# A change to a kernel

A Trainium2 kernel in raw Bass for eight cores. Each change is traced through the code before it is run; then its result is given, and at the end why.

## The inputs

From the reference program:

~~~python
kernel_name = 'mk_seq_postln_d1_jaxref_1024_330853'
def setup_inputs(seed: int = 0):
    np.random.seed(seed)
    _w = jnp.asarray
    def _L0_attn_setup():
        import jax, jax.numpy as jnp
        import numpy as np
        B, N, D_MODEL, H = (4, 2048, 1024, 16)
        key = jax.random.key(seed)
        k1, k2, k3 = jax.random.split(key, 3)
        x = jax.random.normal(k1, (B, N, D_MODEL), dtype=jnp.float32)
        Wqkv = jax.random.normal(k2, (3 * D_MODEL, D_MODEL), dtype=jnp.float32) * 0.02
        bqkv = jnp.zeros((3 * D_MODEL,), dtype=jnp.float32)
        Wo = jax.random.normal(k3, (D_MODEL, D_MODEL), dtype=jnp.float32) * 0.02
        bo = jnp.zeros((D_MODEL,), dtype=jnp.float32)
        return {'x': x, 'Wqkv': Wqkv, 'bqkv': bqkv, 'Wo': Wo, 'bo': bo}
    _L0_attn_in = _L0_attn_setup()
    def _L0_ffn_setup():
        import jax, jax.numpy as jnp
        import numpy as np
        H = 1024
        DFF = 4096
        E_ROUTED = 7
        TOP_K = 2
        def _swiglu(flat, gate_w, up_w, down_w):
            g = flat @ gate_w.T
            up = flat @ up_w.T
            return jax.nn.silu(g) * up @ down_w.T
        key = jax.random.key(seed)
        ks = jax.random.split(key, 8)
        s = 0.02
        return {'x': jax.random.normal(ks[0], (4, 2048, H), jnp.float32), 'shared_up': jax.random.normal(ks[1], (DFF, H), jnp.float32) * s, 'shared_gate': jax.random.normal(ks[2], (DFF, H), jnp.float32) * s, 'shared_down': jax.random.normal(ks[3], (H, DFF), jnp.float32) * s, 'routed_up': jax.random.normal(ks[4], (E_ROUTED, DFF, H), jnp.float32) * s, 'routed_gate': jax.random.normal(ks[5], (E_ROUTED, DFF, H), jnp.float32) * s, 'routed_down': jax.random.normal(ks[6], (E_ROUTED, H, DFF), jnp.float32) * s, 'router_w': jax.random.normal(ks[7], (E_ROUTED, H), jnp.float32) * 0.02}
    _L0_ffn_in = _L0_ffn_setup()
    _d = {
        "L0_attn_x": _L0_attn_in["x"],
        "L0_attn_Wqkv": _L0_attn_in["Wqkv"],
        "L0_attn_bqkv": _L0_attn_in["bqkv"],
        "L0_attn_Wo": _L0_attn_in["Wo"],
        "L0_attn_bo": _L0_attn_in["bo"],
        "L0_ffn_shared_up": _L0_ffn_in["shared_up"],
        "L0_ffn_shared_gate": _L0_ffn_in["shared_gate"],
        "L0_ffn_shared_down": _L0_ffn_in["shared_down"],
        "L0_ffn_routed_up": _L0_ffn_in["routed_up"],
        "L0_ffn_routed_gate": _L0_ffn_in["routed_gate"],
        "L0_ffn_routed_down": _L0_ffn_in["routed_down"],
        "L0_ffn_router_w": _L0_ffn_in["router_w"],
    }
    _x0 = _d["L0_attn_x"]
    _d["L0_attn_x"] = jax.random.normal(jax.random.fold_in(jax.random.key(seed), 1), (4, 4096, 1024), dtype=_x0.dtype)
    del _x0
    return _d
~~~

## The kernel

This version passes the check below. Parts that the changes do not touch are left out, as marked.

~~~python
import numpy as np
import concourse.bass as bass
import concourse.mybir as mybir
from concourse.bass_utils import run_bass_kernel_spmd
F32 = mybir.dt.float32
BF16 = mybir.dt.bfloat16
I32 = mybir.dt.int32
AF = mybir.ActivationFunctionType
ALU = mybir.AluOpType
AX = mybir.AxisListType
B, N, D = 4, 4096, 1024
DFF, NEXP = 4096, 7
TOK = 2048
KC = 8
PAIRS = 8
KT = 32
# ... lines 17 to 22 stand in the diff
CHF = 256
ROW = 3 * KC * CHF
RING = 8
X1N = 12
BLK = 2 * TILES
ITER = PAIRS * QCN * KT
ESN = 4
CONVN = 3
CONV_A = 14
MAIN = [(kind, c) for c in range(8) for kind in (("V", "K", "Q") if c < 4 else ("V", "K"))]
KQ = [m for m in MAIN if m[0] != "V"]
GROUPS = []
for m in MAIN:
    GROUPS.append(m)
    if m in KQ[2:]:
        GROUPS.append(("B", KQ.index(m) - 2))
# ... lines 39 to 45 left out
def build_nc():
    nc = bass.Bass("TRN2", target_bir_lowering=False)
    xt_in = nc.dram_tensor("xt_in", [128, 8, KC, 512], F32, kind="ExternalInput").ap()
    xq = nc.dram_tensor("xq", [TOK, D], F32, kind="ExternalInput").ap()
    wqkv_t = nc.dram_tensor("wqkv_t", [128, PAIRS, 3, KC, 128], F32, kind="ExternalInput").ap()
    wo_t = nc.dram_tensor("wo_t", [128, KC * D], F32, kind="ExternalInput").ap()
    bq_c = nc.dram_tensor("bq_c", [128, 8], F32, kind="ExternalInput").ap()
    bk_c = nc.dram_tensor("bk_c", [128, 8], F32, kind="ExternalInput").ap()
    bo_row = nc.dram_tensor("bo_row", [1, D], F32, kind="ExternalInput").ap()
    bv_row = nc.dram_tensor("bv_row", [1, D], F32, kind="ExternalInput").ap()
    ident32 = nc.dram_tensor("ident32", [128, 128], F32, kind="ExternalInput").ap()
    upper = nc.dram_tensor("upper", [128, 128], F32, kind="ExternalInput").ap()
    grid = nc.dram_tensor("grid", [128, 80], F32, kind="ExternalInput").ap()
    sgt = nc.dram_tensor("sgt", [128, KC, DFF], F32, kind="ExternalInput").ap()
    sut = nc.dram_tensor("sut", [128, KC, DFF], F32, kind="ExternalInput").ap()
    sdt = nc.dram_tensor("sdt", [128, 32, D], F32, kind="ExternalInput").ap()
    wtab = nc.dram_tensor("wtab", [NEXP * NCH * 128, ROW], F32, kind="ExternalInput").ap()
    rw_t = nc.dram_tensor("rw_t", [128, KC, 7], F32, kind="ExternalInput").ap()
    out = nc.dram_tensor("out", [TOK, D], F32, kind="ExternalOutput").ap()
# ... lines 65 to 70 stand in the diff
    bq_s = al("bq_s", [128, 8], F32)
    bk_s = al("bk_s", [128, 8], F32)
    ones_m = al("ones_m", [128, 128], BF16)
    ones_f = al("ones_f", [128, 16], F32)
    upp_s = al("upp_s", [128, 128], BF16)
    grid_s = al("grid_s", [128, 80], F32)
# ... lines 77 to 80 left out
    bob_s = al("bob_s", [128, D], F32)
    bst = al("bst", [128, 2, 12], F32)
    mv = al("mv", [128, NT, 2], F32)
    lnv = al("lnv", [128, NT], F32)
    rstd = al("rstd", [128, NT], F32)
    vecs = al("vecs", [128, 12, NT], F32)
    tok_i = al("tok_i", [128, NT], I32)
    zero_i = al("zero_i", [128, BLK], I32)
    slot_i = al("slot_i", [128, 2, NT], I32)
# ... lines 90 to 93 left out
    widx = al("widx", [128, TILES * NCH], I32)
    esm = al("esm", [128, 4, 8], F32)
    nc.sbuf_base = (nc.sbuf_base + 63) // 64 * 64
    r0 = nc.sbuf_base
    attnT = al("attnT", [128, PAIRS, TOK], BF16)
    xT = al("xT", [128, 8, KC, 512], BF16)
    r0_end = nc.sbuf_base
    nc.sbuf_base = r0
    xg = al("xg", [128, 2, D], BF16)
# ... lines 103 to 105 left out
    y0 = nc.sbuf_base
    ystage = al("ystage", [128, 2, 2, D], F32)
    nc.sbuf_base = y0
    hbuf = al("hbuf", [128, 2, 4, 512], BF16)
    s1b = al("s1b", [128, 4, 512], BF16)
    nc.sbuf_base = r0
# ... lines 112 to 120 left out
    etile = al("etile", [128, TILES, 8], F32)
    eft = al("eft", [128, TILES], F32)
    mbf = al("mbf", [128, NT * 8], BF16)
    assert nc.sbuf_base <= y0
    nc.sbuf_base = r0 + 32768
    acc = al("acc", [128, NT, D], F32)
    assert nc.sbuf_base == r0_end
    a0 = r0_end
    nc.sbuf_base = a0
    wo_s = al("wo_s", [128, KC, D], BF16)
    b0 = nc.sbuf_base
    wg, wu, wd = [], [], []
    for i in range(2):
        wg.append(al(f"wg{i}", [128, KC, 512], BF16))
        wu.append(al(f"wu{i}", [128, KC, 512], BF16))
        wd.append(al(f"wd{i}", [128, 4, D], BF16))
    x1T_base = nc.sbuf_base
    nc.sbuf_base = b0 + 24576
    x1b = al("x1b", [128, X1N, D], BF16)
    assert nc.sbuf_base == x1T_base
    x1T = al("x1T", [128, KC, TOK], BF16)
    a_end = nc.sbuf_base
    assert a_end - a0 == RING * 2 * ROW and a_end <= nc.sbuf_top, (a_end, nc.sbuf_top)
# ... lines 144 to 151 stand in the diff
    q_p = al("q_p", [128, 2, TOK], BF16)
    wqkv_s = al("wqkv_s", [128, 2, 3, KC, 128], BF16)
    es = al("es", [128, ESN, 1024], BF16)
    sq = al("sq", [128, 4, QW], BF16)
    avs = al("avs", [128, 2, QW], F32)
    rcp = al("rcp", [128, QW], F32)
    bvb_s = al("bvb_s", [128, D], BF16)
    assert nc.sbuf_base <= a_end
    pz = nc.psum_base
    pb = [nc.alloc_psum_tensor(f"pb{i}", [128, 512], F32) for i in range(8)]
    nc.psum_base = pz
    pbh = [nc.alloc_psum_tensor(f"pbh{i}", [128, 1024], BF16) for i in range(8)]
# ... lines 164 to 168 left out
    sem = nc.alloc_semaphore
    x_in = [sem(f"x_in{i}") for i in range(8)]
    const_in, constb_in, const_set = sem("const_in"), sem("constb_in"), sem("const_set")
    bvb_in, bob_in = sem("bvb_in"), sem("bob_in")
    wqkv_in = [sem("wqkv_in0"), sem("wqkv_in1")]
    proj_done, proj_copied, sq_set, mx_set = sem("proj_done"), sem("proj_copied"), sem("sq_set"), sem("mx_set")
    mx_step, ln_step, nm_set = sem("mx_step"), sem("ln_step"), sem("nm_set")
    s_done, exp_done, av_done = sem("s_done"), sem("exp_done"), sem("av_done")
    avs_set, rcp_set, attn_set = sem("avs_set"), sem("rcp_set"), sem("attn_set")
    x1d_out = [sem("x1d_out0"), sem("x1d_out1")]
    conv_out = [sem(f"conv_out{i}") for i in range(CONVN)]
    res_in, res_set = sem("res_in"), sem("res_set")
    y_done, z_set, st_set, rstd_set, x1_set = (
        sem("y_done"), sem("z_set"), sem("st_set"), sem("rstd_set"), sem("x1_set"))
    bn_set, ln_set = sem("bn_set"), sem("ln_set")
    x1b_set, xt_done, x1T_set, lg_done = (
        sem("x1b_set"), sem("xt_done"), sem("x1T_set"), sem("lg_done"))
    rt_step, prb_set, rank_done, sort_step = sem("rt_step"), sem("prb_set"), sem("rank_done"), sem("sort_step")
    zero_set, list_out, list_in = sem("zero_set"), sem("list_out"), sem("list_in")
    wg_in, wu_in, wd_in = ([sem(f"{n}{i}") for i in range(2)] for n in ("wg_in", "wu_in", "wd_in"))
    g_done, u_done, silu_set, h_set = sem("g_done"), sem("u_done"), sem("silu_set"), sem("h_set")
    o_done, o_added = sem("o_done"), sem("o_added")
    ring_in = [sem(f"ring_in{i}") for i in range(RING)]
# ... lines 192 to 209 stand in the diff
            n = hp * NG + j
            bank = pb[6 + n % 2]
            if part == 0:
                if n >= 2:
                    t.wait_ge(proj_copied, n - 1)
                if kind == "B":
# ... lines 216 to 218 left out
            if kind == "B":
                mm = t.matmul(bank[:], ones_m[:], sq[:, c % 4, :], start=True, stop=True)
            elif kind == "V":
                for kc in range(KC):
                    mm = t.matmul(bank[:, part * 128:(part + 1) * 128], xT[:, c, kc, part * 128:(part + 1) * 128],
                                  wqkv_s[:, hp % 2, 2, kc, :], start=(kc == 0), stop=(kc == KC - 1))
            else:
                for kc in (2 * part, 2 * part + 1):
                    mm = t.matmul(bank[:], wqkv_s[:, hp % 2, 1 if kind == "K" else 0, kc, :], xT[:, c, kc, :],
                                  start=(kc == 0), stop=(kc == KC - 1))
            if kind == "B" or part == 3:
                mm.then_inc(proj_done, 1)
# ... lines 231 to 234 left out
        for it in range(ITER + 2):
            hp, qc, kt = it // (QCN * KT), it // KT % QCN, it % KT
            if it < ITER:
# ... lines 238 to 241 left out
                for h2 in range(2):
                    hs = slice(h2 * 64, h2 * 64 + 64)
# ... lines 244 to 246 left out
            if it >= 2:
# ... lines 248 to 254 left out
                t.matmul(pb[5][:], V_p[:, pa, ka, 64:192], es[:, ia % ESN, 512:1024],
# ... lines 256 to 264 left out
        for i in range(NT + 3):
            if i < NT:
                if i >= 2:
                    t.wait_ge(z_set, 2 * (i - 1))
                for half in range(2):
                    for kc in range(KC):
                        mm = t.matmul(pb[2 * (i % 2) + half][:], attnT[:, kc, i * 128:(i + 1) * 128],
                                      wo_s[:, kc, half * 512:(half + 1) * 512],
                                      start=(kc == 0), stop=(kc == KC - 1))
                    mm.then_inc(y_done, 1)
            if 2 <= i < NT + 2:
                j = i - 2
                t.wait_ge(x1b_set, j + 1)
                if j >= 2:
                    t.wait_ge(x1T_set, j - 1)
                for kc in range(KC):
                    mm = t.transpose(pbh[4 + j % 2][:, kc * 128:(kc + 1) * 128],
                                     x1b[:, j % X1N, kc * 128:(kc + 1) * 128], idbf[:])
                mm.then_inc(xt_done, 1)
            if i >= 3:
                j = i - 3
                t.wait_ge(x1T_set, j + 1)
                for kc in range(KC):
# ... lines 288 to 327 stand in the diff
                t.matmul(pb[7][:, 128:128 + NT * 8], ones_m[:], mbf[:], start=False, stop=True,
# ... lines 329 to 335 stand in the diff
            t.wait_ge(h_set, s - 1)
            for sub in range(2):
                for kc in range(KC):
                    mm = t.transpose(pbh[2 * sub + s % 2][:, kc * 128:(kc + 1) * 128],
                                     xg[:, sub, kc * 128:(kc + 1) * 128], idbf[:])
                mm.then_inc(g_done if sub == 0 else u_done, 1)
        def routed_down(k):
            tl, c = k // NCH, k % NCH
# ... lines 344 to 350 stand in the diff
            for fb in range(2):
                for sub in range(2):
                    for half in range(2):
                        mm = t.matmul(pb[4 + 2 * sub + half][:], hr[:, k % 2, fb, sub * 128:(sub + 1) * 128],
                                      ring[k % RING][:, 2 * KC * CHF + fb * D + half * 512:2 * KC * CHF + fb * D + half * 512 + 512],
                                      start=(c == 0 and fb == 0), stop=(c == NCH - 1 and fb == 1))
                        if c == NCH - 1 and fb == 1 and half == 1:
                            mm.then_inc(yt_done if sub == 0 else ck_done, 1)
            if c < NCH - 1:
                mm.then_inc(ck_done, 1)
        gathered_transpose(0)
        for k in range(NCK):
            tl, c = k // NCH, k % NCH
            if c == NCH - 1 and tl < TILES - 1:
                gathered_transpose(tl + 1)
            s = chunk_step(k)
            t.wait_ge(ring_in[k % RING], 16 * (k // RING + 1))
            t.wait_ge(h_set, s - 1)
            if c == 0:
                t.wait_ge(h_set, gather_step(tl) + 1)
            for part in range(2):
                for fb in range(2):
                    for kc in range(KC):
                        w0 = (part * KC + kc) * CHF + fb * 128
                        mm = t.matmul(pb[2 * part + s % 2][:, fb * 256:(fb + 1) * 256],
                                      ring[k % RING][:, w0:w0 + 128], xgT[:, tl % 2, kc, :],
                                      start=(kc == 0), stop=(kc == KC - 1))
                mm.then_inc(g_done if part == 0 else u_done, 1)
# ... lines 379 to 384 stand in the diff
        v.memset(ones_f[:], 1.0)
        v.memset(zero_i[:], 0).then_inc(zero_set, 1)
        v.memset(V_p[:, :, :, 64:128], 1.0).then_inc(const_set, 1)
        v.wait_ge(const_set, 1)
        v.wait_ge(const_in, 16 * 3)
        v.wait_ge(bvb_in, 16)
        v.tensor_copy(out=tok_i[:], in_=grid_s[:, g_tok:g_tok + NT]).then_inc(zero_set, 1)
        def evict_projection(hp, j):
            kind, c = GROUPS[j]
            n = hp * NG + j
            bank = pb[6 + n % 2]
# ... lines 396 to 399 left out
            if kind == "V":
                v.tensor_tensor(out=V_p[:, hp % 2, 4 * c:4 * c + 4, :].rearrange("p a (b d) -> p a b d", b=3)[:, :, 0:3:2, :],
# ... lines 402 to 404 left out
                                op=ALU.add).then_inc(proj_copied, 1)
            elif kind == "B":
# ... lines 407 to 411 left out
            else:
                b = KQ.index((kind, c))
                dst = (K_p if kind == "K" else q_p)[:, hp % 2, c * 512:(c + 1) * 512]
                bias = (bk_s if kind == "K" else bq_s)[:, hp:hp + 1]
                v.tensor_scalar(out=dst, in0=bank[:], scalar1=bias, scalar2=None, op0=ALU.add).then_inc(proj_copied, 1)
# ... lines 417 to 420 left out
                v.tensor_tensor(out=sq[:, b % 4, :], in0=dst, in1=dst, op=ALU.mult).then_inc(sq_set, 1)
        def bound(hp):
# ... lines 423 to 426 left out
            v.tensor_tensor(out=mh_s[:, 14:15], in0=mh_s[:, 12:13], in1=mh_s[:, 13:14],
                            op=ALU.mult).then_inc(mx_step, 1)
# ... lines 429 to 431 left out
            v.tensor_scalar(out=nm_s[:, hp % 2:hp % 2 + 1], in0=mh_s[:, 15:16], scalar1=-0.125, scalar2=None,
                            op0=ALU.mult).then_inc(nm_set, 1)
        def evict_attention(n):
# ... lines 435 to 438 left out
            v.tensor_copy(out=avs[:, 0, :], in_=pb[4][:]).then_inc(avs_set, 1)
            v.tensor_copy(out=avs[:, 1, :], in_=pb[5][:]).then_inc(avs_set, 1)
        def scale_attention(n, p):
# ... lines 442 to 446 left out
            if p == 7:
                v.wait_ge(rcp_set, 8 * n + 8)
                v.tensor_tensor(out=attnT[0:64, hp, qs], in0=avs[0:64, 0, :], in1=rcp[0:64, :],
                                op=ALU.mult).then_inc(attn_set, 1)
                v.tensor_tensor(out=attnT[64:128, hp, qs], in0=avs[64:128, 1, :], in1=rcp[64:128, :],
                                op=ALU.mult).then_inc(attn_set, 1)
# ... lines 453 to 469 left out
        def normalise(i):
            v.wait_ge(rstd_set, i + 1)
            v.tensor_scalar(out=acc[:, i, :], in0=acc[:, i, :], scalar1=mv[:, i, 0:1], scalar2=rstd[:, i:i + 1],
                            op0=ALU.subtract, op1=ALU.mult).then_inc(x1_set, 1)
        def evict_x1T(j):
            v.wait_ge(xt_done, j + 1)
            v.tensor_copy(out=x1T[:, :, j * 128:(j + 1) * 128],
                          in_=pbh[4 + j % 2][:].rearrange("p (a b) -> p a b", a=KC)).then_inc(x1T_set, 1)
        for i in range(NT + 3):
            if i < NT:
                v.wait_ge(res_set, i + 1)
                for half in range(2):
                    v.wait_ge(y_done, 2 * i + half + 1)
                    v.tensor_tensor(out=acc[:, i, half * 512:(half + 1) * 512],
                                    in0=acc[:, i, half * 512:(half + 1) * 512],
                                    in1=pb[2 * (i % 2) + half][:], op=ALU.add).then_inc(z_set, 1)
                v.wait_ge(z_set, 2 * i + 2)
# ... lines 487 to 489 left out
                v.bn_stats(out=bst[:, i % 2, 6:12], in_=acc[:, i, 512:1024]).then_inc(bn_set, 1)
                v.wait_ge(bn_set, i + 1)
                v.bn_aggr(out=mv[:, i, :], in_=bst[:, i % 2, :]).then_inc(st_set, 1)
# ... lines 493 to 515 left out
        v.tensor_tensor(out=P, in0=P, in1=vecb(2), op=ALU.mult).then_inc(rt_step, 1)
# ... lines 517 to 521 left out
        v.scalar_tensor_tensor(out=T1, in0=T1, scalar=-64.0, in1=iota64, op0=ALU.mult, op1=ALU.add).then_inc(sort_step, 1)
# ... lines 523 to 527 left out
        v.scalar_tensor_tensor(out=T2, in0=O1, scalar=-2.0, in1=P, op0=ALU.mult, op1=ALU.add).then_inc(rt_step, 1)
# ... lines 529 to 533 left out
        v.scalar_tensor_tensor(out=T1, in0=T1, scalar=-64.0, in1=iota64, op0=ALU.mult, op1=ALU.add).then_inc(sort_step, 1)
# ... lines 535 to 541 left out
        v.tensor_tensor(out=mbf[:].rearrange("p (a b) -> p a b", b=8)[:, :, 0:7], in0=O1, in1=O2,
                        op=ALU.add).then_inc(rt_step, 1)
        v.scalar_tensor_tensor(out=vec(7), in0=vec(3), scalar=1e-9, in1=vec(5), op0=ALU.add,
                               op1=ALU.add).then_inc(sort_step, 1)
# ... lines 546 to 548 left out
        v.tensor_tensor(out=vec(9), in0=vec(3), in1=vec(8), op=ALU.mult).then_inc(sort_step, 1)
        v.tensor_tensor(out=vec(10), in0=vec(5), in1=vec(8), op=ALU.mult).then_inc(sort_step, 1)
        def place_slots():
# ... lines 552 to 554 left out
            v.tensor_copy(out=G, in_=pb[7][:, 128:256].rearrange("p (a b) -> p a b", b=8)[:, :, 0:7]).then_inc(rt_step, 1)
# ... lines 556 to 568 left out
            v.tensor_tensor(out=R, in0=R, in1=I, op=ALU.add).then_inc(sort_step, 1)
            v.wait_ge(rt_step, 16)
            v.tensor_tensor_scan(out=esm[:, 1, 0:7], data0=ones_f[:, 0:7], data1=esm[:, 0, 0:7], initial=0.0,
                                 op0=ALU.mult, op1=ALU.add).then_inc(rt_step, 1)
# ... lines 573 to 575 left out
            v.tensor_tensor(out=etile[:, :, 0:6],
                            in0=grid_s[:, g_tile:g_tile + TILES].unsqueeze(2).broadcast_to([128, TILES, 6]),
                            in1=esm[:, 1, 0:6].unsqueeze(1).broadcast_to([128, TILES, 6]),
                            op=ALU.is_ge).then_inc(sort_step, 1)
            v.wait_ge(rt_step, 18)
            v.tensor_scalar(out=esm[:, 3, 0:7], in0=esm[:, 2, 0:7], scalar1=256.0, scalar2=None,
                            op0=ALU.mult).then_inc(rt_step, 1)
# ... lines 583 to 585 left out
            v.tensor_tensor(out=R, in0=R, in1=esm[:, 3, 0:7].unsqueeze(1).broadcast_to([128, NT, 7]),
                            op=ALU.add).then_inc(rt_step, 1)
            v.wait_ge(sort_step, 15)
            v.scalar_tensor_tensor(out=widx[:].rearrange("p (a b) -> p a b", b=NCH),
                                   in0=eft[:].unsqueeze(2).broadcast_to([128, TILES, NCH]), scalar=float(NCH * 128),
                                   in1=grid_s[:, g_row:g_row + NCH].unsqueeze(1).broadcast_to([128, TILES, NCH]),
                                   op0=ALU.mult, op1=ALU.add).then_inc(sort_step, 1)
            v.wait_ge(rt_step, 20)
            v.tensor_tensor(out=T1, in0=O1, in1=R, op=ALU.mult)
            v.tensor_tensor(out=T2, in0=O2, in1=R, op=ALU.mult).then_inc(rt_step, 1)
# ... lines 596 to 599 left out
            v.tensor_copy(out=slot_i[:], in_=vecs[:, 0:2, :]).then_inc(rt_step, 1)
            v.wait_ge(rt_step, 23)
            v.tensor_scalar(out=lo_i[:], in0=slot_i[:], scalar1=127, scalar2=None, op0=ALU.bitwise_and)
            v.tensor_scalar(out=hi_i[:], in0=slot_i[:], scalar1=7, scalar2=None,
                            op0=ALU.logical_shift_right).then_inc(rt_step, 1)
            v.wait_ge(rt_step, 24)
            v.scalar_tensor_tensor(out=adr_i[:], in0=lo_i[:], scalar=float(BLK), in1=hi_i[:], op0=ALU.mult,
                                   op1=ALU.add).then_inc(rt_step, 1)
        def shared_add(u):
            tc = u % TCN
# ... lines 610 to 635 stand in the diff
            if tl >= 2:
                v.wait_ge(u_done, chunk_step((tl - 1) * NCH - 1) + 1)
            v.tensor_copy(out=xgT[:, tl % 2, :, 0:128], in_=pbh[s % 2][:].rearrange("p (a b) -> p a b", a=KC))
            v.wait_ge(u_done, s + 1)
            v.tensor_copy(out=xgT[:, tl % 2, :, 128:256],
                          in_=pbh[2 + s % 2][:].rearrange("p (a b) -> p a b", a=KC)).then_inc(h_set, 1)
        def evict_tile(tl):
            v.wait_ge(yt_done, tl + 1)
# ... lines 644 to 650 stand in the diff
        evict_gathered(0)
        for k in range(NCK):
            tl, c = k // NCH, k % NCH
            if c == NCH - 1 and tl < TILES - 1:
# ... lines 655 to 661 stand in the diff
                            in0=s1r[:, k % 2].rearrange("p a b -> p (a b)"), in1=pb[2 + s % 2][:],
                            op=ALU.mult).then_inc(h_set, 1)
# ... lines 664 to 691 stand in the diff
            s.wait_ge(mx_step, 2 * hp + 2)
            s.activation(out=mh_s[:, 15:16], in_=mh_s[:, 14:15], func=AF.Ln).then_inc(ln_step, 1)
            s.wait_ge(ln_step, 2 * hp + 1)
            s.activation(out=mh_s[:, 15:16], in_=mh_s[:, 15:16], func=AF.Exp, scale=0.5).then_inc(ln_step, 1)
        bound_root(0)
# ... lines 697 to 707 left out
        for i in range(NT + 1):
            if i < NT:
                s.wait_ge(st_set, i + 1)
                s.activation(out=lnv[:, i:i + 1], in_=mv[:, i, 1:2], func=AF.Ln, bias=eps_s[:]).then_inc(ln_set, 1)
                s.wait_ge(ln_set, i + 1)
                s.activation(out=rstd[:, i:i + 1], in_=lnv[:, i:i + 1], func=AF.Exp, scale=-0.5).then_inc(rstd_set, 1)
            if i >= 1:
                j = i - 1
                s.wait_ge(x1_set, j + 1)
                if j >= X1N:
                    s.wait_ge(x1d_out[0], 16 * (NT - X1N))
                    s.wait_ge(xt_done, j - X1N + 1)
# ... lines 720 to 736 stand in the diff
        for k in range(NCK):
            tl, c = k // NCH, k % NCH
            st = chunk_step(k)
            s.wait_ge(g_done, st + 1)
            if k >= 2:
                s.wait_ge(h_set, chunk_step(k - 2) + 1)
            s.activation(out=s1r[:, k % 2].rearrange("p a b -> p (a b)"), in_=pb[st % 2][:],
                         func=AF.Silu).then_inc(silu_set, 1)
# ... lines 745 to 755 stand in the diff
            for b in range(b0, b1):
                if b >= CONVN:
                    g.wait_ge(conv_out[b % CONVN], 16 * (b // CONVN))
                g.dma_start(out=wbf[b * 128:(b + 1) * 128, :].rearrange("p (a b) -> p a b", b=2048),
                            in_=wtab[b * 128:(b + 1) * 128, :].rearrange("p (a b) -> p a b", b=2048)
                            ).then_inc(conv_out[b % CONVN], 16)
        g.dma_start(out=wqkv_s[:, 0], in_=wqkv_t[:, 0, :, :, :]).then_inc(wqkv_in[0], 16)
        for c in range(8):
            g.dma_start(out=xT[:, c], in_=xt_in[:, c]).then_inc(x_in[c], 16)
            if c == 0:
                g.dma_start(out=bvb_s[:], in_=bass.AP(bv_row.tensor, 0, [[0, 128], [1, D]])).then_inc(bvb_in, 16)
# ... lines 767 to 771 left out
        for hp in range(2, PAIRS):
            g.wait_ge(proj_done, NG * (hp - 1))
            g.dma_start(out=wqkv_s[:, hp % 2], in_=wqkv_t[:, hp, :, :, :]).then_inc(wqkv_in[hp % 2], 16)
            convert((hp - 2) * CONV_A, (hp - 1) * CONV_A)
        g.wait_ge(proj_done, NG * PAIRS)
        for i in range(NT):
            g.dma_start(out=acc[:, i, :], in_=xq[i * 128:(i + 1) * 128, :]).then_inc(res_in, 16)
        g.wait_ge(bob_in, 16)
        for i in range(NT):
# ... lines 781 to 787 stand in the diff
                g.wait_ge(g_done, (fq - 1) * TCN * 4)
            if fq == 1:
                g.wait_ge(xt_done, NT)
                g.wait_ge(x1d_out[0], 16 * (NT - X1N))
                g.wait_ge(x1d_out[1], 16 * X1N)
            g.dma_start(out=wg[par][:], in_=sgt[:, :, fs]).then_inc(wg_in[par], 16)
            if fq >= 2:
                g.wait_ge(u_done, (fq - 1) * TCN * 4)
            g.dma_start(out=wu[par][:], in_=sut[:, :, fs]).then_inc(wu_in[par], 16)
# ... lines 797 to 803 stand in the diff
                g.wait_ge(list_out, 16)
                g.wait_ge(rt_step, 25)
                for k in range(2):
                    for i in range(NT):
                        g.indirect_dma_start(out=slot_d, out_offset=bass.IndirectOffsetOnAxis(adr_i[:, k, i:i + 1], 0),
                                             in_=tok_i[:, i:i + 1], in_offset=None).then_inc(list_out, 16)
# ... lines 810 to 812 left out
        def gather_tokens(tl):
            if tl == 0:
                g.wait_ge(sort_step, 16)
            else:
                g.wait_ge(u_done, gather_step(tl - 1) + 1)
            for sub in range(2):
                g.indirect_dma_start(out=xg[:, sub, :], out_offset=None, in_=x1d,
                                     in_offset=bass.IndirectOffsetOnAxis(list_s[:, 2 * tl + sub:2 * tl + sub + 1], 0),
                                     ).then_inc(xg_in, 16)
        gather_tokens(0)
        for i in range(CONVN):
            g.wait_ge(conv_out[i], 16 * len(range(i, n_conv, CONVN)))
# ... lines 825 to 847 stand in the diff
        y.dma_start(out=grid_s[:], in_=grid).then_inc(const_in, 16)
        y.dma_start(out=bob_s[:], in_=bass.AP(bo_row.tensor, 0, [[0, 128], [1, D]])).then_inc(bob_in, 16)
        for i in range(NT):
# ... lines 851 to 866 stand in the diff
        block.scalar(scalar_program)
        block.gpsimd(gpsimd_program)
        block.sync(sync_program)
    return nc
def _pack_inputs(L0_attn_x, L0_attn_Wqkv, L0_attn_bqkv, L0_attn_Wo, L0_attn_bo,
# ... lines 872 to 893 left out
    bo_row = np.ascontiguousarray(bo.reshape(1, D))
    bv_row = np.ascontiguousarray(bv.reshape(1, D))
    wo_t = np.ascontiguousarray(Wo.T.reshape(KC, 128, D).transpose(1, 0, 2).reshape(128, KC * D))
    def by_k(w):
        return np.ascontiguousarray(np.asarray(w, f32).T.reshape(KC, 128, DFF).transpose(1, 0, 2))
    sgt, sut = by_k(L0_ffn_shared_gate), by_k(L0_ffn_shared_up)
    sdt = np.ascontiguousarray(np.asarray(L0_ffn_shared_down, f32).T.reshape(32, 128, D).transpose(1, 0, 2))
    wtab = np.empty((NEXP, NCH, 128, ROW), f32)
    half = KC * CHF
# ... lines 903 to 918 left out
    shared = dict(wqkv_t=wqkv_t, wo_t=wo_t, bq_c=bq_c, bk_c=bk_c, bo_row=bo_row,
                  bv_row=bv_row, ident32=np.eye(128, dtype=f32),
                  upper=np.triu(np.ones((128, 128), f32), 1), grid=grid,
                  sgt=sgt, sut=sut, sdt=sdt, wtab=wtab, rw_t=rw_t)
# ... lines 923 to 928 left out
        in_maps.append(dict(shared, xt_in=np.ascontiguousarray(xt), xq=np.ascontiguousarray(own)))
# ... lines 930 to 938 left out
~~~

## The check

Each version is built for the chip and then run in the instruction-level simulator with its race detector on. The run must end, and the outputs must be finite and agree with the reference within bounds. A version can fail by a data race, a semaphore race, a deadlock, NaN or inf, wrong values, a read of memory that it has not written, or a refusal by the build. The simulator fills memory that was never written with NaN and refuses most reads of bytes that still belong to an earlier tile.

## Change 1, to the kernel above

~~~diff
--- before.py
+++ after.py
@@ -17,6 +17,7 @@
 QCN, QW = 4, 512
 NT = 16
 FQN = 8
+FA = 6
 TCN = 4
 TILES = (2 * TOK + NEXP * 255) // 256
 NCH = 16
@@ -65,6 +66,7 @@
     wbf = nc.dram_tensor("wbf", [NEXP * NCH * 128, ROW], BF16, kind="Internal").ap()
     x1d = nc.dram_tensor("x1d", [TOK, D], BF16, kind="Internal").ap()
     slot_d = nc.dram_tensor("slot_d", [128 * BLK, 1], I32, kind="Internal").ap()
+    x1td = nc.dram_tensor("x1td", [128, KC, TOK], BF16, kind="Internal").ap()
     ybuf = nc.dram_tensor("ybuf", [TILES * 256, D], F32, kind="Internal").ap()
     al = nc.alloc_sbuf_tensor
     idbf = al("idbf", [128, 128], BF16)
@@ -144,8 +146,21 @@
     nc.sbuf_base = a0
     ring = [al(f"ring{i}", [128, ROW], BF16) for i in range(RING)]
     nc.sbuf_base = a0
-    yg = al("yg", [128, 3, 2, D], F32)
-    outb = al("outb", [128, 3, D], F32)
+    wg2, wu2, wd2 = [], [], []
+    for i in range(2):
+        nc.sbuf_base = a0 + 61440 * i
+        wg2.append(al(f"wg2{i}", [128, KC, 512], BF16))
+        wu2.append(al(f"wu2{i}", [128, KC, 512], BF16))
+        wd2.append(al(f"wd2{i}", [128, 4, D], BF16))
+    outb = al("outb", [128, 2, D], F32)
+    s1e = al("s1e", [128, 4, 512], BF16)
+    assert nc.sbuf_base <= a_end
+    nc.sbuf_base = a0 + 24576
+    x1T2 = al("x1T2", [128, TCN, KC, 512], BF16)
+    assert nc.sbuf_base <= a0 + 61440
+    nc.sbuf_base = r0
+    yg = al("yg", [128, 2, 2, D], F32)
+    assert nc.sbuf_base <= y0
     nc.sbuf_base = b0
     K_p = al("K_p", [128, 2, N], BF16)
     V_p = al("V_p", [128, 2, KT, 192], BF16)
@@ -192,18 +207,26 @@
     xg_in, ck_done = sem("xg_in"), sem("ck_done")
     yt_done, yv_set, ya_set = sem("yt_done"), sem("yv_set"), sem("ya_set")
     y_out = [sem("y_out0"), sem("y_out1")]
-    yg_in = [sem(f"yg_in{i}") for i in range(3)]
+    yg_in = [sem(f"yg_in{i}") for i in range(2)]
+    x1td_out = sem("x1td_out")
+    x1T2_in = [sem(f"x1T2_in{i}") for i in range(TCN)]
+    wg2_in, wu2_in, wd2_in = ([sem(f"{n}{i}") for i in range(2)] for n in ("wg2_in", "wu2_in", "wd2_in"))
     f_set, fst_set, fbn_set, fln_set, frs_set, fo_set = (
         sem("f_set"), sem("fst_set"), sem("fbn_set"), sem("fln_set"), sem("frs_set"), sem("fo_set"))
-    store_out = [sem(f"store_out{i}") for i in range(3)]
+    store_out = [sem(f"store_out{i}") for i in range(2)]
     SH_UNITS = FQN * TCN
-    SH_STEPS = SH_UNITS * 4
+    UA = FA * TCN
+    SA = UA * 4
     NCK = TILES * NCH
+    def shared_step(i):
+        return i if i < SA else i + 17 * TILES
+    def shared_silu(i):
+        return i + 1 if i < SA else i + 1 + NCK
     def chunk_step(k):
         t, c = k // NCH, k % NCH
-        return SH_STEPS + 1 + 17 * t + c + (1 if c == NCH - 1 and t < TILES - 1 else 0)
+        return SA + 1 + 17 * t + c + (1 if c == NCH - 1 and t < TILES - 1 else 0)
     def gather_step(t):
-        return SH_STEPS if t == 0 else SH_STEPS + 17 * t - 1
+        return SA if t == 0 else SA + 17 * t - 1
     def tensor_program(t):
         def project(hp, j, part):
             kind, c = GROUPS[j]
@@ -288,40 +311,59 @@
                     mm = t.matmul(pb[6][:, j * 8:j * 8 + 7], x1T[:, kc, j * 128:(j + 1) * 128], rw_s[:, kc, 0:7],
                                   start=(kc == 0), stop=(kc == KC - 1))
                 mm.then_inc(lg_done, 1)
+        def shared_up(u):
+            fq, tc = u // TCN, u % TCN
+            par = fq % 2
+            w_g, w_u = (wg[par], wu[par]) if fq < FA else (wg2[fq - FA], wu2[fq - FA])
+            if tc == 0:
+                if fq < FA:
+                    t.wait_ge(wg_in[par], 16 * (fq // 2 + 1))
+                    t.wait_ge(wu_in[par], 16 * (fq // 2 + 1))
+                else:
+                    t.wait_ge(wg2_in[fq - FA], 16)
+                    t.wait_ge(wu2_in[fq - FA], 16)
+            if u == 0:
+                t.wait_ge(z_set, 2 * NT)
+            if UA <= u < UA + TCN:
+                t.wait_ge(x1T2_in[tc], 16)
+            for fsub in range(4):
+                st = shared_step(u * 4 + fsub)
+                if st >= 2:
+                    t.wait_ge(h_set, st - 1)
+                for kc in range(KC):
+                    xs = x1T[:, kc, tc * 512:(tc + 1) * 512] if u < UA else x1T2[:, tc, kc, :]
+                    mm = t.matmul(pb[st % 2][:], w_g[:, kc, fsub * 128:(fsub + 1) * 128], xs,
+                                  start=(kc == 0), stop=(kc == KC - 1))
+                mm.then_inc(g_done, 1)
+                for kc in range(KC):
+                    xs = x1T[:, kc, tc * 512:(tc + 1) * 512] if u < UA else x1T2[:, tc, kc, :]
+                    mm = t.matmul(pb[2 + st % 2][:], w_u[:, kc, fsub * 128:(fsub + 1) * 128], xs,
+                                  start=(kc == 0), stop=(kc == KC - 1))
+                mm.then_inc(u_done, 1)
         def shared_down(u):
-            par = (u // TCN) % 2
-            t.wait_ge(h_set, 4 * (u + 1))
-            t.wait_ge(wd_in[par], 16 * (u // TCN // 2 + 1))
+            fq = u // TCN
+            w_d = wd[fq % 2] if fq < FA else wd2[fq - FA]
+            t.wait_ge(h_set, shared_step(4 * u + 3) + 1)
+            if fq < FA:
+                t.wait_ge(wd_in[fq % 2], 16 * (fq // 2 + 1))
+            else:
+                t.wait_ge(wd2_in[fq - FA], 16)
             for o in range(8):
                 ts, half = o // 2, o % 2
                 if u == 0 and o == 0:
                     t.wait_ge(rt_step, 13)
+                if u == UA and o == 0:
+                    t.wait_ge(yv_set, 2 * TILES)
+                    t.wait_ge(ya_set, 2 * TILES)
                 if u * 8 + o >= 4:
                     t.wait_ge(o_added, u * 8 + o - 3)
                 for fsub in range(4):
                     mm = t.matmul(pb[4 + o % 4][:], hbuf[:, u % 2, fsub, ts * 128:(ts + 1) * 128],
-                                  wd[par][:, fsub, half * 512:(half + 1) * 512],
+                                  w_d[:, fsub, half * 512:(half + 1) * 512],
                                   start=(fsub == 0), stop=(fsub == 3))
                 mm.then_inc(o_done, 1)
-        for u in range(SH_UNITS):
-            par, tc = (u // TCN) % 2, u % TCN
-            if tc == 0:
-                t.wait_ge(wg_in[par], 16 * (u // TCN // 2 + 1))
-                t.wait_ge(wu_in[par], 16 * (u // TCN // 2 + 1))
-            if u == 0:
-                t.wait_ge(z_set, 2 * NT)
-            for fsub in range(4):
-                i = u * 4 + fsub
-                if i >= 2:
-                    t.wait_ge(h_set, i - 1)
-                for kc in range(KC):
-                    mm = t.matmul(pb[i % 2][:], wg[par][:, kc, fsub * 128:(fsub + 1) * 128],
-                                  x1T[:, kc, tc * 512:(tc + 1) * 512], start=(kc == 0), stop=(kc == KC - 1))
-                mm.then_inc(g_done, 1)
-                for kc in range(KC):
-                    mm = t.matmul(pb[2 + i % 2][:], wu[par][:, kc, fsub * 128:(fsub + 1) * 128],
-                                  x1T[:, kc, tc * 512:(tc + 1) * 512], start=(kc == 0), stop=(kc == KC - 1))
-                mm.then_inc(u_done, 1)
+        for u in range(UA):
+            shared_up(u)
             if u == 0:
                 t.wait_ge(rt_step, 12)
                 t.matmul(pb[7][:, 0:NT * 8], upp_s[:], mbf[:], start=True, stop=True)
@@ -329,7 +371,7 @@
                          skip_group_check=True).then_inc(rank_done, 1)
             else:
                 shared_down(u - 1)
-        shared_down(SH_UNITS - 1)
+        shared_down(UA - 1)
         def gathered_transpose(tl):
             s = gather_step(tl)
             t.wait_ge(xg_in, 32 * (tl + 1))
@@ -344,7 +386,7 @@
             t.wait_ge(h_set, chunk_step(k) + 1)
             if c == 0:
                 if tl == 0:
-                    t.wait_ge(o_added, SH_UNITS * 8)
+                    t.wait_ge(o_added, UA * 8)
                 else:
                     t.wait_ge(yv_set, 2 * tl)
                     t.wait_ge(ya_set, 2 * tl)
@@ -379,6 +421,11 @@
             if k > 0:
                 routed_down(k - 1)
         routed_down(NCK - 1)
+        for u in range(UA, SH_UNITS):
+            shared_up(u)
+            if u > UA:
+                shared_down(u - 1)
+        shared_down(SH_UNITS - 1)
     def vector_program(v):
         v.memset(eps_s[:], 1e-5)
         v.memset(ones_m[:], 1.0)
@@ -610,26 +657,34 @@
             for o in range(8):
                 ts, half = o // 2, o % 2
                 v.wait_ge(o_done, u * 8 + o + 1)
+                if u >= SH_UNITS - TCN:
+                    v.wait_ge(f_set, 2 * (tc * 4 + ts) + 2)
                 if u >= TCN:
                     v.wait_ge(o_added, (u - TCN) * 8 + o + 1)
                 else:
                     v.wait_ge(x1b_set, tc * 4 + ts + 1)
                 dst = acc[:, tc * 4 + ts, half * 512:(half + 1) * 512]
                 v.tensor_tensor(out=dst, in0=dst, in1=pb[4 + o % 4][:], op=ALU.add).then_inc(o_added, 1)
-        for u in range(SH_UNITS):
+        def shared_gate(u, fsub):
+            i = u * 4 + fsub
+            st = shared_step(i)
+            v.wait_ge(u_done, st + 1)
+            v.wait_ge(silu_set, shared_silu(i))
+            if u >= 2:
+                v.wait_ge(o_done, (u - 1) * 8)
+            if u == UA and fsub == 0:
+                v.wait_ge(y_out[0], 32 * len(range(0, TILES, 2)))
+            s1 = s1b if u < UA else s1e
+            v.tensor_tensor(out=hbuf[:, u % 2, fsub, :], in0=s1[:, fsub, :], in1=pb[2 + st % 2][:],
+                            op=ALU.mult).then_inc(h_set, 1)
+        for u in range(UA):
             for fsub in range(4):
-                i = u * 4 + fsub
-                v.wait_ge(u_done, i + 1)
-                v.wait_ge(silu_set, i + 1)
-                if u >= 2:
-                    v.wait_ge(o_done, (u - 1) * 8)
-                v.tensor_tensor(out=hbuf[:, u % 2, fsub, :], in0=s1b[:, fsub, :], in1=pb[2 + i % 2][:],
-                                op=ALU.mult).then_inc(h_set, 1)
+                shared_gate(u, fsub)
             if u == 0:
                 place_slots()
             else:
                 shared_add(u - 1)
-        shared_add(SH_UNITS - 1)
+        shared_add(UA - 1)
         def evict_gathered(tl):
             s = gather_step(tl)
             v.wait_ge(g_done, s + 1)
@@ -644,7 +699,7 @@
             if tl >= 2:
                 v.wait_ge(y_out[tl % 2], 32 * (tl // 2))
             if tl == 0:
-                v.wait_ge(o_done, SH_UNITS * 8)
+                v.wait_ge(o_done, UA * 8)
             for half in range(2):
                 v.tensor_copy(out=ystage[:, tl % 2, 0, half * 512:(half + 1) * 512],
                               in_=pb[4 + half][:]).then_inc(yv_set, 1)
@@ -655,7 +710,7 @@
                 evict_gathered(tl + 1)
             s = chunk_step(k)
             v.wait_ge(u_done, s + 1)
-            v.wait_ge(silu_set, SH_STEPS + k + 1)
+            v.wait_ge(silu_set, SA + k + 1)
             if k >= 2:
                 v.wait_ge(ck_done, k - 1)
             v.tensor_tensor(out=hr[:, k % 2].rearrange("p a b -> p (a b)"),
@@ -664,28 +719,46 @@
             if c == 0 and tl > 0:
                 evict_tile(tl - 1)
         evict_tile(TILES - 1)
+        def combine(i):
+            v.wait_ge(yg_in[i % 2], 32 * (i // 2 + 1))
+            v.wait_ge(o_added, (UA + i // 4 + 1) * 8)
+            v.scalar_tensor_tensor(out=acc[:, i, :], in0=yg[:, i % 2, 0, :], scalar=vecs[:, 9, i:i + 1],
+                                   in1=acc[:, i, :], op0=ALU.mult, op1=ALU.add).then_inc(f_set, 1)
+            v.wait_ge(f_set, 2 * i + 1)
+            v.scalar_tensor_tensor(out=acc[:, i, :], in0=yg[:, i % 2, 1, :], scalar=vecs[:, 10, i:i + 1],
+                                   in1=acc[:, i, :], op0=ALU.mult, op1=ALU.add).then_inc(f_set, 1)
         def finish(i):
             v.wait_ge(frs_set, i + 1)
-            if i >= 3:
-                v.wait_ge(store_out[i % 3], 16 * (i // 3))
-            v.tensor_scalar(out=outb[:, i % 3, :], in0=acc[:, i, :], scalar1=mv[:, i, 0:1], scalar2=rstd[:, i:i + 1],
+            if i >= 2:
+                v.wait_ge(store_out[i % 2], 16 * (i // 2))
+            v.tensor_scalar(out=outb[:, i % 2, :], in0=acc[:, i, :], scalar1=mv[:, i, 0:1], scalar2=rstd[:, i:i + 1],
                             op0=ALU.subtract, op1=ALU.mult).then_inc(fo_set, 1)
-        for i in range(NT):
-            v.wait_ge(yg_in[i % 3], 32 * (i // 3 + 1))
-            v.scalar_tensor_tensor(out=acc[:, i, :], in0=yg[:, i % 3, 0, :], scalar=vecs[:, 9, i:i + 1],
-                                   in1=acc[:, i, :], op0=ALU.mult, op1=ALU.add).then_inc(f_set, 1)
-            v.wait_ge(f_set, 2 * i + 1)
-            v.scalar_tensor_tensor(out=acc[:, i, :], in0=yg[:, i % 3, 1, :], scalar=vecs[:, 10, i:i + 1],
-                                   in1=acc[:, i, :], op0=ALU.mult, op1=ALU.add).then_inc(f_set, 1)
+        def statistics(i):
             v.wait_ge(f_set, 2 * i + 2)
+            v.wait_ge(o_added, (SH_UNITS - TCN + i // 4 + 1) * 8)
             if i >= 2:
                 v.wait_ge(fst_set, i - 1)
             v.bn_stats(out=bst[:, i % 2, 0:6], in_=acc[:, i, 0:512])
             v.bn_stats(out=bst[:, i % 2, 6:12], in_=acc[:, i, 512:1024]).then_inc(fbn_set, 1)
             v.wait_ge(fbn_set, i + 1)
             v.bn_aggr(out=mv[:, i, :], in_=bst[:, i % 2, :]).then_inc(fst_set, 1)
-            if i >= 1:
-                finish(i - 1)
+        for u in range(UA, SH_UNITS):
+            for fsub in range(4):
+                shared_gate(u, fsub)
+                if UA < u <= UA + TCN:
+                    combine((u - UA - 1) * 4 + fsub)
+                if u >= SH_UNITS - 2:
+                    i = (u - SH_UNITS + 2) * 4 + fsub
+                    statistics(i)
+                    if i >= 1:
+                        finish(i - 1)
+            if u > UA:
+                shared_add(u - 1)
+        for i in range(8, NT):
+            if i == 12:
+                shared_add(SH_UNITS - 1)
+            statistics(i)
+            finish(i - 1)
         finish(NT - 1)
     def scalar_program(s):
         def bound_root(hp):
@@ -720,17 +793,21 @@
                 s.copy(out=x1b[:, j % X1N, :], in_=acc[:, j, :]).then_inc(x1b_set, 1)
         s.wait_ge(rt_step, 3)
         s.activation(out=prb[:, :, 0:7], in_=lgt[:, :, 0:7], func=AF.Exp).then_inc(prb_set, 1)
-        for i in range(SH_STEPS):
-            s.wait_ge(g_done, i + 1)
-            if i >= 4:
-                s.wait_ge(h_set, i - 3)
-            s.activation(out=s1b[:, i % 4, :], in_=pb[i % 2][:], func=AF.Silu).then_inc(silu_set, 1)
+        def shared_silu_step(i):
+            st = shared_step(i)
+            s.wait_ge(g_done, st + 1)
+            if 4 <= i < SA or i >= SA + 4:
+                s.wait_ge(h_set, st - 3)
+            s1 = s1b if i < SA else s1e
+            s.activation(out=s1[:, i % 4, :], in_=pb[st % 2][:], func=AF.Silu).then_inc(silu_set, 1)
+        for i in range(SA):
+            shared_silu_step(i)
         def evict_tile(tl):
             s.wait_ge(ck_done, (tl + 1) * NCH)
             if tl >= 2:
                 s.wait_ge(y_out[tl % 2], 32 * (tl // 2))
             if tl == 0:
-                s.wait_ge(o_done, SH_UNITS * 8)
+                s.wait_ge(o_done, UA * 8)
             for half in range(2):
                 s.copy(out=ystage[:, tl % 2, 1, half * 512:(half + 1) * 512],
                        in_=pb[6 + half][:]).then_inc(ya_set, 1)
@@ -745,11 +822,18 @@
             if c == 0 and tl > 0:
                 evict_tile(tl - 1)
         evict_tile(TILES - 1)
-        for i in range(NT):
+        def root(i):
             s.wait_ge(fst_set, i + 1)
             s.activation(out=lnv[:, i:i + 1], in_=mv[:, i, 1:2], func=AF.Ln, bias=eps_s[:]).then_inc(fln_set, 1)
             s.wait_ge(fln_set, i + 1)
             s.activation(out=rstd[:, i:i + 1], in_=lnv[:, i:i + 1], func=AF.Exp, scale=-0.5).then_inc(frs_set, 1)
+        s.wait_ge(ck_done, NCK)
+        for i in range(SA, SH_UNITS * 4):
+            shared_silu_step(i)
+            if i >= SH_UNITS * 4 - 8:
+                root(i - SH_UNITS * 4 + 8)
+        for i in range(8, NT):
+            root(i)
     def gpsimd_program(g):
         n_conv = NEXP * NCH
         def convert(b0, b1):
@@ -781,7 +865,7 @@
             g.wait_ge(res_in, 16 * NT)
             g.tensor_tensor(out=acc[:, i, :], in0=acc[:, i, :], in1=bob_s[:], op=ALU.add).then_inc(res_set, 1)
         g.wait_ge(attn_set, PAIRS * 8)
-        for fq in range(FQN):
+        for fq in range(FA):
             par = fq % 2
             fs = slice(fq * 512, (fq + 1) * 512)
             if fq >= 2:
@@ -797,7 +881,7 @@
             if fq >= 2:
                 g.wait_ge(o_done, (fq - 1) * TCN * 8)
             g.dma_start(out=wd[par][:], in_=sdt[:, 4 * fq:4 * fq + 4, :]).then_inc(wd_in[par], 16)
-            convert(6 * CONV_A + fq * (n_conv - 6 * CONV_A) // FQN, 6 * CONV_A + (fq + 1) * (n_conv - 6 * CONV_A) // FQN)
+            convert(6 * CONV_A + fq * (n_conv - 6 * CONV_A) // FA, 6 * CONV_A + (fq + 1) * (n_conv - 6 * CONV_A) // FA)
             if fq == 1:
                 g.wait_ge(zero_set, 2)
                 g.dma_start(out=slot_d.rearrange("(p b) o -> p (b o)", p=128), in_=zero_i[:]).then_inc(list_out, 16)
@@ -825,23 +909,31 @@
         for k in range(NCK):
             tl, c = k // NCH, k % NCH
             if k < 3:
-                g.wait_ge(o_done, (FQN - 1) * TCN * 8)
+                g.wait_ge(o_done, (FA - 1) * TCN * 8)
             elif k < RING:
-                g.wait_ge(o_done, SH_UNITS * 8)
+                g.wait_ge(o_done, UA * 8)
+                g.wait_ge(x1td_out, 16)
             else:
                 g.wait_ge(ck_done, k - RING + 1)
             g.indirect_dma_start(out=ring[k % RING][:], out_offset=None, in_=wbf,
                                  in_offset=bass.IndirectOffsetOnAxis(widx[:, k:k + 1], 0)).then_inc(ring_in[k % RING], 16)
             if c == 9 and tl < TILES - 1:
                 gather_tokens(tl + 1)
+        for n in range(2):
+            fs = slice((FA + n) * 512, (FA + n + 1) * 512)
+            g.wait_ge(ck_done, (NCK - RING + 2, NCK - 1)[n])
+            g.dma_start(out=wg2[n][:], in_=sgt[:, :, fs]).then_inc(wg2_in[n], 16)
+            g.dma_start(out=wu2[n][:], in_=sut[:, :, fs]).then_inc(wu2_in[n], 16)
+            g.dma_start(out=wd2[n][:], in_=sdt[:, 4 * (FA + n):4 * (FA + n) + 4, :]).then_inc(wd2_in[n], 16)
+        g.wait_ge(ck_done, NCK)
         for i in range(2):
             g.wait_ge(y_out[i], 32 * len(range(i, TILES, 2)))
         for i in range(NT):
-            if i >= 3:
-                g.wait_ge(f_set, 2 * (i - 2))
+            if i >= 2:
+                g.wait_ge(f_set, 2 * (i - 1))
             for k in range(2):
-                g.indirect_dma_start(out=yg[:, i % 3, k, :], out_offset=None, in_=ybuf,
-                                     in_offset=bass.IndirectOffsetOnAxis(slot_i[:, k, i:i + 1], 0)).then_inc(yg_in[i % 3], 16)
+                g.indirect_dma_start(out=yg[:, i % 2, k, :], out_offset=None, in_=ybuf,
+                                     in_offset=bass.IndirectOffsetOnAxis(slot_i[:, k, i:i + 1], 0)).then_inc(yg_in[i % 2], 16)
     def sync_program(y):
         y.dma_start(out=bq_s[:], in_=bq_c).then_inc(const_in, 16)
         y.dma_start(out=bk_s[:], in_=bk_c).then_inc(const_in, 16)
@@ -851,16 +943,23 @@
             y.wait_ge(x1b_set, i + 1)
             y.dma_start(out=x1d[i * 128:(i + 1) * 128, :], in_=x1b[:, i % X1N, :]
                         ).then_inc(x1d_out[0 if i < NT - X1N else 1], 16)
+        y.wait_ge(x1T_set, NT)
+        y.dma_start(out=x1td, in_=x1T[:]).then_inc(x1td_out, 16)
         for tl in range(TILES):
+            if tl == TILES - 1:
+                y.wait_ge(x1td_out, 16)
+                y.wait_ge(ck_done, NCK - RING + 5)
+                for tc in range(TCN):
+                    y.dma_start(out=x1T2[:, tc], in_=x1td[:, :, tc * 512:(tc + 1) * 512]).then_inc(x1T2_in[tc], 16)
             y.wait_ge(yv_set, 2 * (tl + 1))
             y.dma_start(out=ybuf[tl * 256:tl * 256 + 128, :], in_=ystage[:, tl % 2, 0, :]).then_inc(y_out[tl % 2], 16)
             y.wait_ge(ya_set, 2 * (tl + 1))
             y.dma_start(out=ybuf[tl * 256 + 128:tl * 256 + 256, :], in_=ystage[:, tl % 2, 1, :]).then_inc(y_out[tl % 2], 16)
         for i in range(NT):
             y.wait_ge(fo_set, i + 1)
-            y.dma_start(out=out[i * 128:(i + 1) * 128, :], in_=outb[:, i % 3, :]).then_inc(store_out[i % 3], 16)
-        for i in range(3):
-            y.wait_ge(store_out[i], 16 * len(range(i, NT, 3)))
+            y.dma_start(out=out[i * 128:(i + 1) * 128, :], in_=outb[:, i % 2, :]).then_inc(store_out[i % 2], 16)
+        for i in range(2):
+            y.wait_ge(store_out[i], 16 * len(range(i, NT, 2)))
     with nc.Block() as block:
         block.tensor(tensor_program)
         block.vector(vector_program)
~~~

### Trace

1. Hunks in order.
 - Constants: `FA = 6`, so FQ blocks 0..5 run before the routed part and 6..7 after.
 - DRAM: new `x1td` holds a copy of `x1T`.
 - SBUF: `wg2/wu2/wd2`, `x1T2`, `outb` and `s1e` are laid over `ring`; `yg` moves to `r0` with two slots.
 - Semaphores: `yg_in` and `store_out` shrink to two; `x1td_out`, `x1T2_in` and six weight semaphores are new.
 - Step maps: `shared_step`, `shared_silu`, and `SA` in `chunk_step` and `gather_step`.
 - Tensor program: `shared_up` and `shared_down` as functions, a second loop after `routed_down(NCK - 1)`, banks 0..7.
 - Vector program: `shared_gate`, `combine`, `statistics`, `finish`, and a new tail loop.
 - Scalar program: `shared_silu_step`, `root`.
 - Gpsimd program: six weight blocks, convert divided by FA, `x1td_out` wait, second weight loads, two-slot gathers.
 - Sync program: store of `x1T`, load of `x1T2`, two-slot output.

2. Numbers. TILES = 5881 // 256 = 22, NCK = 352, UA = 24, SA = 96, SH_UNITS = 32. A ring slot is 6144 * 2 = 12288 bytes and the ring 98304.

3. Does the overlay fit and match the freed slots? From a0: set 0 takes 0..24576 (slots 0, 1); `x1T2` takes 24576..57344 (slots 2, 3, 4), below 61440; set 1 takes 61440..86016 (slots 5, 6); `outb` takes 86016..94208 and `s1e` ends at 98304, both in slot 7. That equals a_end exactly, so the assert `nc.sbuf_base <= a_end` holds.

4. Are those slots free when written? 352 is a multiple of 8, so slots 0..7 last serve chunks 344..351, and `ck_done` rises once per chunk. Set 0 waits 346, which covers chunks to 345. Set 1 waits 351, which covers 350. `x1T2` waits `NCK - RING + 5` = 349, which covers 348. Scalar waits `s.wait_ge(ck_done, NCK)` before `s1e`. Each count is exact.

5. Does early ring filling destroy `x1T`? `x1T` lies at 65536..98304, slots 5 to 7. Slots from 3 on wait `g.wait_ge(x1td_out, 16)` and `o_done` at 192. Slots 0..2 end at 36864, inside wo_s and weight set 0, whose last user is fq 4. Waiting `(FA - 1) * TCN * 8` = 160 covers units 0..19. The store itself follows `y.wait_ge(x1T_set, NT)`. Closed.

6. Does a step number slip? gather_step(0) = 96, chunk 0 = 97, gather_step(1) = 112, chunk 15 = 113. Tile 21 runs 454..469. shared_step(96) = 96 + 374 = 470, the next number. `h_set`, `g_done` and `u_done` rise once per step, gathers included. `silu_set` skips the 22 gathers, and `i + 1 + NCK` agrees: 449 at i = 96. PSUM pairs are guarded by `t.wait_ge(h_set, st - 1)`, meaning step st - 2 has been multiplied out. `s1e` reuse at i >= 100 waits st - 3, which covers the step four back.

7. Is `hbuf` safe over `ystage`? `hbuf` is 8192 bytes at y0, exactly stage slot 0. Even tiles number 11, and vector waits `y_out[0]` at 352 before the first gate of unit 24. The phase-two half `s1e` avoids slot 1, which tile 21 may still be storing. `yg` is 16384 bytes at r0 and gpsimd waits `ck_done` 352 first, after the last hr reads. Lines 103 to 105 are left out, so y0 itself is not summed here; the assert `nc.sbuf_base <= y0` covers it.

8. Banks 4..7 at the second phase: `shared_down(24)` waits `yv_set` 44 and `ya_set` 44, so tile 21 is evicted. At the first routed chunk, `o_added` 192 is reached by `shared_add(23)`, issued before `evict_gathered(0)`. Closed.

9. Can the sync wait on `ck_done` 349 block the stores? Chunk 348 is tile 21, c = 12. It needs tile 20 evicted, which waits only on stores of tile 18. Those were issued already, so no cycle forms here.

10. Now the vector tail, by hand. Before it, `shared_add` has run for units 0..23, and each adds 8, so `o_added` = 192. u = 24: four gates, no combine, and `if u > UA` is false, so no add. u = 25, fsub = 0: `shared_gate(25, 0)`, then the test `UA < u <= UA + TCN` holds, so `combine(0)` runs. It waits `yg_in[0]` at 32, and then `v.wait_ge(o_added, (UA + i // 4 + 1) * 8)` with i = 0, which is 25 * 8 = 200.

11. Who raises `o_added` from 192 to 200? The printed increment is in `shared_add`, by vector itself, and the eight missing ones belong to `shared_add(24)`. That call is `shared_add(u - 1)` under `if u > UA`, placed after the fsub loop of u = 25. It therefore stands behind `combine(0)` to `combine(3)` on the same engine. The Trainium skill's PSUM page calls the VectorE queue strict FIFO, so a later instruction cannot pass the wait.

12. Could another engine supply the count? Tensor, gpsimd and scalar only wait on or ignore `o_added` in the printed lines. Every other wait agrees with eight per unit from vector: `o_added` 192 gates `routed_down(0)`, and `shared_down` waits `u * 8 + o - 3`. So the value stays at 192 and vector stops for good.

13. What follows the stop: tensor can run the first four outputs of `shared_down(24)`, then waits `o_added` 193. Its units past 25 lack `h_set`, scalar lacks `g_done`, sync lacks `fo_set`, and gpsimd lacks `f_set` 2 after filling two `yg` slots. No engine can release vector.

14. Are the other tail waits misaligned too? `statistics(0)` at u = 30 needs (28 + 1) * 8 = 232, and `shared_add(28)` ends u = 29. i = 8 needs 248, given by `shared_add(30)` at the end of u = 31. i = 12 needs 256, and `shared_add(31)` is called just before it. Those are sound; only `combine` asks for a unit added one place too late. The `f_set` wait in `shared_add(28)` would be met if `combine` ran.

15. Weighing: the overlays, step maps and bank handovers close by exact counts, and no earlier unordered access was found. The self-wait in `combine(0)`, 200 against a reachable 192, occurs on every schedule. The forecast is a hang in the vector program's tail, after the routed part completes.

Verdict before the run: it deadlocks (chance of passing: 3 in 100).

### Result

The version deadlocked.

~~~text
DeadlockException: Deadlock detected!
simulate(): machine quiescent with 5 timeline(s) still parked — deadlock:
  Core 0: DVE waits for an instruction of its own.
  Core 0: DVE is stuck at I-33747 (EventSemaphore, just before kernel.py:725): o_added (Sem164) is 192 and must be >= 200. DVE I-33780 (TensorTensor, kernel.py:667) would add 1, but comes 33 instructions after this wait, on the same engine; 63 more instructions would add to it.
  Core 0: PE is stuck at I-28603 (EventSemaphore, just before kernel.py:335): h_set (Sem162) is 475 and must be >= 476. DVE I-33754 (TensorTensor, kernel.py:678) would add 1, but comes 7 instructions after I-33747, where DVE is stuck; 26 more instructions would add to it.
  Core 0: ACT is stuck at I-38973 (EventSemaphore, just before kernel.py:802): g_done (Sem159) is 477 and must be >= 478. PE I-28611 (Matmult, kernel.py:335) would add 1, but comes 8 instructions after I-28603, where PE is stuck; 24 more instructions would add to it.
  Core 0: SP is stuck at I-40914 (EventSemaphore, just before kernel.py:960): fo_set (Sem198) is 0 and must be >= 1. DVE I-34051 (TensorScalarPtr, kernel.py:734) would add 1, but comes 304 instructions after I-33747, where DVE is stuck; 15 more instructions would add to it.
  Core 0: PL is stuck at I-40710 (EventSemaphore, just before kernel.py:935): f_set (Sem193) is 0 and must be >= 2. DVE I-33748 (TensorScalarPtr, kernel.py:725) would add 1, but comes 1 instruction after I-33747, where DVE is stuck; 31 more instructions would add to it.
~~~

## Trying a fix

Steps 10 to 12 found this. DVE stands in `combine(0)` on `o_added` 192 against 200, with the adder, `shared_add(24)`, behind it on DVE. The stop at `h_set` 475 is the gate of unit 25, `fsub` 0. Moving `combine` one unit later keeps the count it needs.

~~~diff
--- before.py
+++ after.py
@@ -746,6 +746,6 @@
             for fsub in range(4):
                 shared_gate(u, fsub)
-                if UA < u <= UA + TCN:
-                    combine((u - UA - 1) * 4 + fsub)
+                if UA + 1 < u <= UA + TCN + 1:
+                    combine((u - UA - 2) * 4 + fsub)
                 if u >= SH_UNITS - 2:
                     i = (u - SH_UNITS + 2) * 4 + fsub
~~~

`combine` now runs in units 26 to 29. It asks for 200, 208, 216 and 224, which `shared_add(24)` to `shared_add(27)` supply at the ends of units 25 to 28. `combine(0)` to `combine(3)` still precede `shared_add(28)`, and all sixteen precede `statistics(0)`. No buffer grows. The remaining risk is a fault in the tail that the stop hid; the printed counts show none, though some lines are left out. Chance of passing: 90 in 100.

The patched version passed the check.

The run confirms that the tail ends without a hang or reported race and with outputs in bounds; the patched version was not run on a chip. The patch cures the fault: `combine` now follows the adds it waits for. It gives up the interleaving of `combine(0)` to `combine(3)` with the gates of unit 25, and each later group also runs one unit later. The printed code shows no other fault in the tail.

## Why change 1 failed

The deciding rule is from the Trainium skill's PSUM page: ScalarE, VectorE and GpSimdE queues are strict FIFO. A count that only a later instruction of the same engine supplies can therefore never be reached.

Before the change the final loop stood after `shared_add(SH_UNITS - 1)` in the vector program. Every shared add had been issued ahead of the first combine.

A chip would likely hang as well: an unsatisfiable semaphore wait is the first cause that the skill's page on debugging hangs names (not run).

The trace in hindsight. Step 11 decided it, and step 14 placed the slip: `combine` asks for a unit that is added one place too late.

Step 13 is false in "tensor can run the first four outputs of `shared_down(24)`, then waits `o_added` 193". Tensor issues `shared_up(25)` first, and its last sub-block, step 477, waits `h_set` 476 while the value is 475, so `shared_down(24)` is never reached.

Step 9 is false in "waits only on stores of tile 18": `evict_tile(20)` also waits `yt_done` 21 on vector and `ck_done` 336 on scalar. The absence of a cycle there still holds.

Step 7 leaves y0 unsummed, because the lines that fix it are left out. The patched version's run agrees with steps 4 to 9 on the overlays and handovers, and with step 14 on the `statistics` waits, which the failing run did not reach.

To carry over. When work is interleaved into a loop, take each wait on a semaphore that only the waiting engine raises, and compare its target with the increments that this engine's program has issued before it, not with the total the loop will reach.
